# A change to a kernel

A Trainium2 kernel in raw Bass. Each change is traced through the code before it is run; then its result is given, and at the end why.

## The inputs

From the reference program:

~~~python
kernel_name = 'mk_flamingo_gated_d2_seqx_r4_b9a48d'
~~~

The reference program's inputs, by name, type and shape:

~~~text
x: float32 [16, 112, 256]
ctx_1024: float32 [16, 375, 256]
g_xattn: float32 [2]
g_ffn: float32 [2]
L0_xattn_Wq: float32 [16, 256, 16]
L0_xattn_bq: float32 [16, 16]
L0_xattn_Wk: float32 [16, 256, 16]
L0_xattn_bk: float32 [16, 16]
L0_xattn_Wv: float32 [16, 256, 16]
L0_xattn_bv: float32 [16, 16]
L0_xattn_Wo: float32 [256, 256]
L0_xattn_bo: float32 [256]
L0_ffn_router_w: float32 [256, 14]
L0_ffn_rms_w: float32 [14, 256]
L0_ffn_w1: float32 [14, 256, 512]
L0_ffn_w2: float32 [14, 512, 256]
L0_ffn_rms_w_s: float32 [2, 256]
L0_ffn_w1_s: float32 [2, 256, 512]
L0_ffn_w2_s: float32 [2, 512, 256]
L1_xattn_Wq: float32 [256, 256]
L1_xattn_bq: float32 [256]
L1_xattn_Wk: float32 [256, 256]
L1_xattn_bk: float32 [256]
L1_xattn_Wv: float32 [256, 256]
L1_xattn_bv: float32 [256]
L1_xattn_Wo: float32 [256, 256]
L1_xattn_bo: float32 [256]
L1_ffn_router_w: float32 [4, 256]
L1_ffn_rn_g: float32 [256]
L1_ffn_rn_b: float32 [256]
L1_ffn_w1: float32 [4, 256, 512]
L1_ffn_ln_g: float32 [4, 512]
L1_ffn_ln_b: float32 [4, 512]
L1_ffn_w2: float32 [4, 512, 256]
L1_ffn_on_g: float32 [256]
L1_ffn_on_b: float32 [256]
~~~

## The kernel

This version passes the check below. Parts that the changes do not touch are left out, as marked.

~~~python
from contextlib import ExitStack
import concourse.bass as bass
from concourse import mybir
ALU = mybir.AluOpType
ACT = mybir.ActivationFunctionType
AX = mybir.AxisListType.X
F32 = mybir.dt.float32
BF16 = mybir.dt.bfloat16
U32 = mybir.dt.uint32
P = 128
B, T, D = 16, 112, 256
S, SC, C = 375, 3, 125
# ... lines 13 to 77 left out
def l0_attention(nc, k, a, xd):
    with ExitStack() as ctx:
# ... lines 80 to 197 left out
        with nc.Block(no_gpsimd_drain=True) as block:
# ... lines 199 to 610 left out
            def _(dve):
# ... lines 612 to 671 left out
                def finish(b, g):
                    dve.wait_ge(o_full, b.b * NH + g + 1)
                    nc.vector.reciprocal(rden[:, g % 2, :], psO[:, :, DH]).then_inc(rden_done, 1)
                    dve.wait_ge(rden_done, b.b * NH + g + 1)
                    nc.vector.tensor_tensor(
                        attn[:, bass.ds(b.b, 1), g * QH * DH:(g + 1) * QH * DH].rearrange("p o (h d) -> p (o h) d", d=DH),
                        psO[:, :, 0:DH], rden[:, g % 2, :].unsqueeze(2).broadcast_to([T, QH, DH]), ALU.mult).then_inc(o_free, 1)
# ... lines 679 to 688 left out
                def emit(p, b, n, ws, x, l):
# ... lines 690 to 692 left out
                    for s in range(NJ):
# ... lines 694 to 703 left out
                        if row is not None and s % 2 == 1:
                            finish(row, g)
# ... lines 706 to 1362 left out
HB = B // 2
NB1 = (2 * HB * T - E1 - (2 * HB * T - E1) % P) // P + E1
MOST = -(-HB * T // P)
class Ready:
    def __init__(self, nc, k, ctx):
# ... lines 1368 to 1376 left out
        self.bexp = sb("bexp", [1, 2, NB1], mybir.dt.int32)
        self.trib = sb("trib", [T, 2, T], BF16)
        self.order, self.ones = sb("order", [T, E1], F32), sb("ones", [T, E1], F32)
        self.iota = sb("iota", [T, MOST + NB1], F32)
# ... lines 1381 to 1390 left out
        self.of, self.bexf = sb("of", [1, NB1, E1], F32), sb("bexf", [1, NB1], F32)
# ... lines 1392 to 1425 left out
def bases(nc, f, link, h):
# ... lines 1427 to 1432 left out
    link(ts(f.base[:], f.base[:], float(P), float(h * NB1 * P), ALU.mult, ALU.add))
# ... lines 1434 to 1440 left out
def block_experts(nc, f, link, h):
    link(nc.vector.tensor_tensor(f.of[:], f.iota[0:1, MOST:].unsqueeze(2).broadcast_to([1, NB1, E1]),
                                 f.incl[0:1].unsqueeze(1).broadcast_to([1, NB1, E1]), ALU.is_ge))
# ... lines 1444 to 1450 left out
def l1_attention(nc, k, a, yd, xd, f1, ahead):
    with ExitStack() as ctx:
# ... lines 1453 to 1495 left out
        iota_i = sb("iotai", [T, MOST + NB1], mybir.dt.int32)
# ... lines 1497 to 1528 left out
        with nc.Block(no_gpsimd_drain=True) as block:
# ... lines 1530 to 1555 left out
            def _(pool):
# ... lines 1557 to 1574 left out
                for i in range(FIRST, LAST):
# ... lines 1576 to 1591 left out
                    if i == 1:
                        nc.gpsimd.iota(iota_i[:, 0:MOST], pattern=[[P, MOST]], base=0, channel_multiplier=0).then_inc(iota_done, 1)
                        nc.gpsimd.iota(iota_i[:, MOST:], pattern=[[1, NB1]], base=0, channel_multiplier=0).then_inc(iota_done, 1)
# ... lines 1595 to 1905 left out
                    if i == RANK:
                        dve.wait_ge(rank_read, 1)
                        bases(nc, f1, link, 0)
                    if i == FIRST:
                        query_weights()
                    if i == -3:
                        value_weights()
                        x_low(0, X2, xt_hi, xt_lo)
                    if i == 0:
                        front(4)
                    if batch(i + 5) and i != -1:
                        front(i + 5)
                    if batch(i - 1):
                        b = i - 1
                        nc.vector.reciprocal(rden[:, b:b + 1], den[:, b:b + 1]).then_inc(rden_done, 1)
                        dve.wait_ge(y1_full, b + 1)
                        dve.wait_ge(rden_done, b + 1)
                        stt(k.xs[:, b, :], k.ps[:T, Y1, :D], rden[:, b:b + 1], k.xs[:, b, :], ALU.mult, ALU.add).then_inc(y1_used, 1)
                        dve.wait_ge(y1_used, b + 1)
                        nc.vector.bn_stats(stats3[:, b, :], k.xs[:, b, :]).then_inc(st3_done, 1)
                        dve.wait_ge(st3_done, b + 1)
                        nc.vector.bn_aggr(mv3[:, b, :], stats3[:, b, :]).then_inc(var3_done, 1)
                        if b % 2 == 1:
                            p = b // 2
                            dve.wait_ge(var3_done, b + 1)
                            ts(v3[:, two(p)], mv3[:, two(p), 1], LN_EPS, None, ALU.add).then_inc(v3_ready, 1)
                    if i % 2 == 0 and 0 < (i + 2) // 2 < NP:
                        x_low((i + 2) // 2, X2, xt_hi, xt_lo)
                    if i % 2 == 0 and pair((i - 4) // 2):
                        x_low((i - 4) // 2, X3, xt3_hi, xt3_lo)
                    if i == 2:
                        router()
                    if i == 4:
                        dve.wait_ge(iota_done, 2)
                        nc.vector.tensor_copy(f1.iota[:], iota_i[:]).then_inc(made, 1)
                        dve.wait_ge(tri_done, 2)
                        nc.vector.tensor_copy(f1.trib[:, 0, :], tri[:]).then_inc(made, 1)
                        nc.vector.memset(f1.trib[:, 1, :], 1.0).then_inc(made, 1)
                        nc.vector.memset(f1.Mb[:, HB, :], 0.0).then_inc(made, 1)
                        nc.vector.memset(f1.ones[:], 1.0).then_inc(made, 1)
                        for e in range(E1):
                            nc.vector.memset(f1.order[:, e:e + 1], float(E1 - e)).then_inc(made, 1)
                    if i == RANK:
                        places(nc, f1, link, 0).then_inc(pos_done, 1)
                    if i == RANK + 1:
                        block_experts(nc, f1, link, 0).then_inc(pos_done, 1)
                    if i == 8:
                        dve.wait_ge(vec_in, 64)
                        ts(f1.on[:], f1.on[:], k.tg_f[:T, 1:2], None, ALU.mult).then_inc(on_done, 1)
                dve.wait_ge(log_full, NP)
                nc.vector.tensor_copy(f1.logits[:, f1.half(1)], logits[:, f1.half(1), :]).then_inc(log_done, 1)
                dve.wait_ge(log_done, 2)
def l1_experts(nc, k, a, f1, xd, yd):
    with ExitStack() as ctx:
        sb = lambda name, shape, dt: k.sb("f1_" + name, shape, dt, ctx)
        sem = lambda name: k.sem("f1_" + name)
        w1, w2, ln, on = f1.w1, f1.w2, f1.ln, f1.on
        BLOCKS = 2 * NB1
        RING, AHEAD = 4, 6
        xg = sb("xg", [P, RING, D], F32)
        xgT = [sb(f"xgT{p}", [P, 2, KD, P], BF16) for p in ("hi", "lo")]
        stats, mv = sb("stats", [P, 2, 6], F32), sb("mv", [P, 2, 2], F32)
        std, rstd, shift, eps = (sb(n, [P, 2], F32) for n in ("std", "rstd", "shift", "eps"))
        warm = sb("warm", [P, 1], F32)
        z = sb("z", [P, 2, HID], F32)
        rf = sb("rf", [P, 2, HM, P], F32)
        rh, rl = sb("rh", [P, 2, HM, P], BF16), sb("rl", [P, 2, HM, P], BF16)
        yo = sb("yo", [P, 3, D], F32)
        yg = sb("yg", [T, 2, B, D], F32)
        acc = sb("acc", [T, B, D], F32)
        fstats, fmv = sb("fstats", [T, B, 6], F32), sb("fmv", [T, B, 2], F32)
        fstd, frstd = sb("fstd", [T, B], F32), sb("frstd", [T, B], F32)
        xg_in, y_st = [sem(f"xgin{i}") for i in range(RING)], [sem(f"yst{i}") for i in range(3)]
        yg_in = [sem(f"ygin{b}") for b in range(B)]
        (eps_set, x_full, x_hi, x_lo, up_full, st_done, var_done, std_done, rstd_done, shift_done, z_done, t_full, relu_done,
         r_hi, r_lo, y_full, y_out, exp_ready, exp_done, mb_done, rank_done, rank_read, pos_done, bexp_done, step,
         gates_done, beta_done, first_done, sum_done, fst_done, fvar_done, fstd_done, frstd_done, scale_done, x_done, stored, warmed) = (
            sem(s) for s in ("epsset", "xfull", "xhi", "xlo", "upfull", "st", "var", "std", "rstd", "shift", "z", "tfull",
                             "relu", "rhi", "rlo", "yfull", "yout", "expready", "exp", "mb", "rankdone", "rankread", "pos",
                             "bexp", "step", "gates", "beta", "first", "sum", "fst", "fvar", "fstd", "frstd", "scale",
# ... lines 1986 to 1998 stand in the diff
                def store(j):
                    sp.wait_ge(x_done, j + 1)
                    sp.dma_start(a["out"][j], k.xs[:, j, :]).then_inc(stored, 16)
                late = list(range(B))
                for b in range(BLOCKS + AHEAD):
                    if b < BLOCKS:
                        if b % NB1 == 0:
                            sp.wait_ge(k.dispatched, 16 * 2 * HB * (b // NB1 + 1))
                        if b >= RING:
                            sp.wait_ge(x_full, b - RING + 1)
                        sp.dma_start(xg[:, b % RING, :], xd[b * P:(b + 1) * P, :]).then_inc(xg_in[b % RING], 16)
                    d = b - AHEAD
                    if d >= 0:
                        sp.wait_ge(y_out, d + 1)
                        sp.dma_start(yd[d * P:(d + 1) * P, :], yo[:, d % 3, :]).then_inc(y_st[d % 3], 16)
                    if b >= STORE and (b - STORE) % 2 == 0:
                        store(late.pop(0))
                for j in late:
                    store(j)
                sp.wait_ge(stored, 16 * B)
            @block.tensor
            def _(pe):
                expert = {}
                def expert_of(s):
                    return pe.value_load(f1.bexp[0:1, s // NB1, s % NB1:s % NB1 + 1], min_val=0, max_val=E1 - 1)
                def turned(g):
                    pe.wait_ge(xg_in[g % RING], 16 * (g // RING + 1))
                    at_least(pe, x_lo, g - 1)
                    for t in range(KD):
                        last = nc.tensor.transpose(k.ps[:, 6 + g % 2, t * P:(t + 1) * P], xg[:, g % RING, t * P:(t + 1) * P], k.ident[:])
                    last.then_inc(x_full, 1)
                def up(s):
                    pe.wait_ge(x_lo, s + 1)
                    at_least(pe, z_done, s - 1)
                    e = expert[s]
                    three_products(nc, k.ps[:, s % 2, :], [(xgT[0][:, s % 2, t, :], xgT[1][:, s % 2, t, :]) for t in range(KD)],
                                   [tuple(w[:, bass.ds(e, 1), t, :].rearrange("p o n -> p (o n)") for w in w1)
                                    for t in range(KD)]).then_inc(up_full, 1)
                def turn_hidden(t):
                    pe.wait_ge(z_done, t + 1)
                    at_least(pe, relu_done, HM * (t - 1))
                    for m in range(HM):
                        last = nc.tensor.transpose(k.ps[:, 2 + t % 2, m * P:(m + 1) * P], z[:, t % 2, m * P:(m + 1) * P], k.ident[:])
                    last.then_inc(t_full, 1)
                def down(m):
                    pe.wait_ge(r_lo, m + 1)
                    at_least(pe, y_out, m - 1)
                    if m == 1:
                        pe.wait_ge(rank_read, 1)
                    e = expert.pop(m)
                    three_products(nc, k.ps[:, 4 + m % 2, 0:D], [(rh[:, m % 2, i, :], rl[:, m % 2, i, :]) for i in range(HM)],
                                   [tuple(w[:, bass.ds(e, 1), i, :].rearrange("p o n -> p (o n)") for w in w2)
                                    for i in range(HM)]).then_inc(y_full, 1)
                expert[0] = expert_of(0)
                for n in STEPS:
                    g, s, t, m = (block_at(n + d) for d in (2, 0, -1, -2))
                    if n == RANK:
                        pe.wait_ge(mb_done, 1)
                        rank_products(nc, f1, rank).then_inc(rank_done, 1)
                    if s is not None:
                        up(s)
                        if s + 1 < BLOCKS:
                            if s + 1 == NB1:
                                pe.wait_ge(bexp_done, 1)
                            expert[s + 1] = expert_of(s + 1)
                    if t is not None:
                        turn_hidden(t)
                    if g is not None:
                        turned(g)
                    if m is not None:
                        down(m)
            @block.scalar
            def _(act):
                act.wait_ge(eps_set, 1)
                def x_high(g):
                    act.wait_ge(x_full, g + 1)
                    at_least(act, up_full, g - 1)
                    nc.scalar.activation(xgT[0][:, g % 2], k.ps[:, 6 + g % 2, 0:KD * P].rearrange("p (t n) -> p t n", t=KD),
                                         ACT.Copy).then_inc(x_hi, 1)
                def deviation(s):
                    act.wait_ge(var_done, s + 1)
                    at_least(act, rstd_done, s - 1)
                    nc.scalar.activation(std[:, s % 2:s % 2 + 1], mv[:, s % 2, 1:2], ACT.Sqrt, bias=eps[:, 0:1]).then_inc(std_done, 1)
                def relu(t, e, chunks):
                    for i in chunks:
                        nc.scalar.activation(rf[:, t % 2, i, :], k.ps[:, 2 + t % 2, i * P:(i + 1) * P], ACT.Relu,
                                             bias=ln[:, 1, bass.ds(e, 1), i], scale=ln[:, 0, bass.ds(e, 1), i]).then_inc(relu_done, 1)
                def normed(s):
                    act.wait_ge(shift_done, s + 1)
                    at_least(act, t_full, s - 1)
                    nc.scalar.activation(z[:, s % 2, :], k.ps[:, s % 2, :], ACT.Identity, bias=shift[:, s % 2:s % 2 + 1],
                                         scale=rstd[:, s % 2:s % 2 + 1]).then_inc(z_done, 1)
                def first(j):
                    if j == 0:
                        act.wait_ge(gates_done, 1)
                    act.wait_ge(yg_in[j], 32)
                    nc.scalar.activation(acc[:, j, :], yg[:, 0, j, :], ACT.Copy, scale=f1.gate[:, 0, j:j + 1]).then_inc(first_done, 1)
                def last_deviation(j):
                    act.wait_ge(fvar_done, j + 1)
                    nc.scalar.activation(fstd[:, j:j + 1], fmv[:, j, 1:2], ACT.Sqrt, bias=eps[:T, 0:1]).then_inc(fstd_done, 1)
                act.wait_ge(exp_ready, 1)
                nc.scalar.activation(f1.EX[:], f1.L[:], ACT.Exp).then_inc(exp_done, 1)
                nc.scalar.activation(warm[:], eps[:, 0:1], ACT.Sqrt).then_inc(warmed, 1)
                for n in STEPS:
                    g, s, t = (block_at(n + d) for d in (2, 0, -1))
                    if t is not None:
                        if t == NB1:
                            act.wait_ge(bexp_done, 1)
                        e = act.value_load(f1.bexp[0:1, t // NB1, t % NB1:t % NB1 + 1], min_val=0, max_val=E1 - 1)
# ... lines 2108 to 2113 stand in the diff
                        relu(t, e, range(HM // 2, HM))
                    if s is not None:
                        normed(s)
                    if g is not None:
# ... lines 2118 to 2125 stand in the diff
                    if j > HB:
                        last_deviation(j - 1)
            @block.gpsimd
            def _(pool):
                rows = [(i, b) for b in range(HB, B) for i in range(2)]
                def low(t):
                    pool.wait_ge(r_hi, t + 1)
                    at_least(pool, y_full, t - 1)
                    nc.gpsimd.tensor_tensor(rl[:, t % 2], rf[:, t % 2], rh[:, t % 2], ALU.subtract).then_inc(r_lo, 1)
                def scatter(i, b):
                    nc.gpsimd.indirect_dma_start(
                        out=xd, out_offset=bass.IndirectOffsetOnAxis(f1.pos[:, i, b:b + 1], 0),
                        in_=k.xn[:, b, :], in_offset=None, bounds_check=NBLK * P - 1, oob_is_err=True).then_inc(k.dispatched, 16)
                def gather(j):
                    written = NB1 if j < HB else BLOCKS
                    for i in range(2):
                        nc.gpsimd.indirect_dma_start(
                            out=yg[:, i, j, :], out_offset=None, in_=yd[0:written * P, :],
                            in_offset=bass.IndirectOffsetOnAxis(f1.pos[:, i, j:j + 1], 0),
                            bounds_check=written * P - 1, oob_is_err=True).then_inc(yg_in[j], 16)
                def add_beta(j):
                    nc.gpsimd.tensor_tensor(k.xs[:, j, :], k.xs[:, j, :], on[:, 1, :], ALU.add).then_inc(beta_done, 1)
                plain = list(range(B))
                for n in STEPS:
                    t = block_at(n - 1)
                    if t is not None:
                        low(t)
                    if n == SCATTER:
                        pool.wait_ge(pos_done, 1)
                    if n >= SCATTER and rows:
                        scatter(*rows.pop(0))
                        scatter(*rows.pop(0))
                    elif plain and n >= 1:
                        add_beta(plain.pop(0))
                    if gathers_of(n) is not None:
                        j = gathers_of(n)
                        if j == 0:
                            for i in range(3):
                                pool.wait_ge(y_st[i], 16 * len(range(i, NB1, 3)))
                        gather(j)
                for i in range(3):
                    pool.wait_ge(y_st[i], 16 * len(range(i, BLOCKS, 3)))
                for j in range(HB, B):
                    gather(j)
            @block.vector
            def _(dve):
                link = linker(dve, step)
                tt, ts, stt = nc.vector.tensor_tensor, nc.vector.tensor_scalar, nc.vector.scalar_tensor_tensor
                nc.vector.memset(eps[:], LN_EPS).then_inc(eps_set, 1)
                def x_low(g):
                    dve.wait_ge(x_hi, g + 1)
                    tt(xgT[1][:, g % 2], k.ps[:, 6 + g % 2, 0:KD * P].rearrange("p (t n) -> p t n", t=KD), xgT[0][:, g % 2],
                       ALU.subtract).then_inc(x_lo, 1)
                def moments(s):
                    dve.wait_ge(up_full, s + 1)
                    nc.vector.bn_stats(stats[:, s % 2, :], k.ps[:, s % 2, :]).then_inc(st_done, 1)
# ... lines 2182 to 2187 stand in the diff
                    dve.wait_ge(rstd_done, s + 1)
                    stt(shift[:, s % 2:s % 2 + 1], mv[:, s % 2, 0:1], -1.0, rstd[:, s % 2:s % 2 + 1],
                        ALU.mult, ALU.mult).then_inc(shift_done, 1)
                def high(t):
                    dve.wait_ge(relu_done, HM * t + HM)
                    at_least(dve, y_full, t - 1)
                    nc.vector.tensor_copy(rh[:, t % 2], rf[:, t % 2]).then_inc(r_hi, 1)
                def out(m):
                    dve.wait_ge(y_full, m + 1)
                    if m >= 3:
                        dve.wait_ge(y_st[m % 3], 16 * (m // 3))
                    nc.vector.tensor_copy(yo[:, m % 3, :], k.ps[:, 4 + m % 2, 0:D]).then_inc(y_out, 1)
                def combine(j):
# ... lines 2201 to 2206 stand in the diff
                    nc.vector.bn_aggr(fmv[:, j, :], fstats[:, j, :]).then_inc(fvar_done, 1)
# ... lines 2208 to 2213 stand in the diff
                    dve.wait_ge(scale_done, j + 1)
                    dve.wait_ge(beta_done, j + 1)
                    stt(k.xs[:, j, :], acc[:, j, :], frstd[:, j:j + 1], k.xs[:, j, :], ALU.mult, ALU.add).then_inc(x_done, 1)
                shifted_logits(nc, k, f1, link, 1, f1.logits[:, f1.half(1)]).then_inc(exp_ready, 1)
                dve.wait_ge(exp_ready, 1)
                pick_first(nc, f1, link, 1)
                pick_second(nc, f1, link, 1).then_inc(mb_done, 1)
                for n in STEPS:
                    g, s, t, m = (block_at(n + d) for d in (2, 0, -1, -2))
                    if n == RANK:
                        dve.wait_ge(rank_done, 1)
# ... lines 2225 to 2230 stand in the diff
                        out(m)
                    if g is not None:
                        x_low(g)
                    if n == GATES:
                        dve.wait_ge(exp_done, 1)
                        gates(nc, f1, link).then_inc(gates_done, 1)
                        dve.wait_ge(gates_done, 1)
                    if n == PLACE:
                        dve.wait_ge(rank_read, 1)
# ... lines 2240 to 2254 stand in the diff
        @block.sync
        def _(sp):
            sp.dma_start(out.rearrange("b t d -> t b d"), k.xs[:]).then_inc(stored, 16)
            sp.wait_ge(stored, 16)
def build(nc, a, out, stages=4):
    a = dict(a, out=out)
    with ExitStack() as ctx:
        k = Core(nc, ctx)
        xd = nc.dram_tensor("f0_xd", (NBLK * P, D), F32, kind="Internal").ap()
        yd = nc.dram_tensor("f0_yd", (NBLK * P, D), F32, kind="Internal").ap()
        l0_attention(nc, k, a, xd)
        k.release()
        ahead = Ahead(nc, k, ctx)
        if stages >= 2:
            l0_experts(nc, k, a, xd, yd, k.filled, ahead)
            k.release()
        if stages >= 3:
            ahead.features(k, ctx, "a1_cT")
            f1 = Ready(nc, k, ctx)
            l1_attention(nc, k, a, yd, xd, f1, ahead)
            k.release()
        if stages >= 4:
            y1 = nc.dram_tensor("f1_yd", (2 * NB1 * P, D), F32, kind="Internal").ap()
            l1_experts(nc, k, a, f1, xd, y1)
        else:
            store(nc, k, out)
def kernel(**inputs):
    import numpy as np
    import concourse.bacc as bacc
    from concourse import mybir as m
    from concourse.bass_utils import run_bass_kernel_spmd
    keep = np.ascontiguousarray
    by_feature = lambda v: keep(np.reshape(v, (KD, P)).T)
    of = {n: np.asarray(v) for n, v in inputs.items()}
    a = {"x": of["x"], "ctx": of["ctx_1024"], "ctxT": np.transpose(of["ctx_1024"], (0, 2, 1)),
         "g_xattn": of["g_xattn"], "g_ffn": of["g_ffn"], "L1_Wk": of["L1_xattn_Wk"]}
    for n in ("Wq", "Wk", "Wv"):
        a["L0_" + n] = np.reshape(np.transpose(of["L0_xattn_" + n], (1, 0, 2)), (D, D))
    a["L0_Wo"] = of["L0_xattn_Wo"]
    for n in ("Wq", "Wv"):
        a["L1_" + n] = of["L1_xattn_" + n]
    a["L1_Wo"] = of["L1_xattn_Wo"].T
    for layer in ("L0", "L1"):
        for n in ("bq", "bk", "bv"):
            a[f"{layer}_{n}"] = by_feature(of[f"{layer}_xattn_{n}"])
        a[f"{layer}_bo"] = of[f"{layer}_xattn_bo"]
    for n in ("router_w", "w1", "w2", "w1_s", "w2_s"):
        a["F0_" + n] = of["L0_ffn_" + n]
    for n in ("rms_w", "rms_w_s"):
        v = of["L0_ffn_" + n]
        a["F0_" + n] = np.transpose(np.reshape(v, (v.shape[0], KD, P)), (2, 0, 1))
    for n in ("w1", "w2", "on_g", "on_b"):
        a["F1_" + n] = of["L1_ffn_" + n]
    a["F1_router_w"] = of["L1_ffn_router_w"].T
    for n in ("rn_g", "rn_b"):
        a["F1_" + n] = by_feature(of["L1_ffn_" + n])
    for n in ("ln_g", "ln_b"):
        a["F1_" + n] = np.transpose(np.reshape(of["L1_ffn_" + n], (E1, HM, P)), (2, 0, 1))
    a = {n: keep(v) for n, v in a.items()}
    nc = bacc.Bacc("TRN2", target_bir_lowering=False, num_devices=1)
    args = {n: nc.dram_tensor(n, v.shape, m.dt.from_np(v.dtype), kind="ExternalInput").ap() for n, v in a.items()}
    out = nc.dram_tensor("out", (B, T, D), m.dt.float32, kind="ExternalOutput").ap()
    build(nc, args, out)
    return run_bass_kernel_spmd(nc, [a], core_ids=[0]).results[0]["out"]
~~~

## The check

Each version is built for the chip and then run in the instruction-level simulator with its race detector on. The run must end, and the outputs must be finite and agree with the reference within bounds. A version can fail by a data race, a semaphore race, a deadlock, NaN or inf, wrong values, a read of memory that it has not written, or a refusal by the build. The simulator fills memory that was never written with NaN and refuses most reads of bytes that still belong to an earlier tile.

## Change 1, to the kernel above

~~~diff
--- before.py
+++ after.py
@@ -1986,13 +1986,14 @@
                              "x", "stored", "warmed"))
         rank = k.ps[:T, 5, D:D + (HB + 1) * E1].rearrange("p (b e) -> p b e", e=E1)
         block_at = lambda n: n if 0 <= n < BLOCKS else None
-        STEPS = range(-2, BLOCKS + 5)
+        STEPS = range(-2, BLOCKS + 6)
         GATES, RANK, PLACE, SCATTER = 0, 1, 2, 3
         GATHER, COMBINE = NB1 + 4, NB1 + 6
         gathers_of = lambda n: (n - GATHER) // 2 if n >= GATHER and (n - GATHER) % 2 == 0 and (n - GATHER) // 2 < HB else None
         first_of = lambda n: (n - COMBINE) // 2 if n >= COMBINE and (n - COMBINE) % 2 == 0 and (n - COMBINE) // 2 < HB else None
         second_of = lambda n: first_of(n - 1)
-        STORE = NB1 + 11
+        third_of = lambda n: first_of(n - 2)
+        STORE = NB1 + 12
         with nc.Block(no_gpsimd_drain=True) as block:
             @block.sync
             def _(sp):
@@ -2108,6 +2109,8 @@
                         act.wait_ge(t_full, t + 1)
                         at_least(act, r_lo, t - 1)
                         relu(t, e, range(0, HM // 2))
+                    if third_of(n) is not None:
+                        last_deviation(third_of(n))
                     if s is not None:
                         deviation(s)
                     if t is not None:
@@ -2118,8 +2121,6 @@
                         x_high(g)
                     if first_of(n) is not None:
                         first(first_of(n))
-                    if second_of(n) is not None:
-                        last_deviation(second_of(n))
                 for j in range(HB, B + 1):
                     if j < B:
                         first(j)
@@ -2182,6 +2183,7 @@
                     at_least(dve, std_done, s - 1)
                     dve.wait_ge(st_done, s + 1)
                     nc.vector.bn_aggr(mv[:, s % 2, :], stats[:, s % 2, :]).then_inc(var_done, 1)
+                def shifted(s):
                     dve.wait_ge(std_done, s + 1)
                     at_least(dve, z_done, s - 1)
                     nc.vector.reciprocal(rstd[:, s % 2:s % 2 + 1], std[:, s % 2:s % 2 + 1]).then_inc(rstd_done, 1)
@@ -2201,6 +2203,7 @@
                     dve.wait_ge(yg_in[j], 32)
                     dve.wait_ge(first_done, j + 1)
                     stt(acc[:, j, :], yg[:, 1, j, :], f1.gate[:, 1, j:j + 1], acc[:, j, :], ALU.mult, ALU.add).then_inc(sum_done, 1)
+                def sum_moments(j):
                     dve.wait_ge(sum_done, j + 1)
                     nc.vector.bn_stats(fstats[:, j, :], acc[:, j, :]).then_inc(fst_done, 1)
                     dve.wait_ge(fst_done, j + 1)
@@ -2208,6 +2211,7 @@
                 def finish(j):
                     dve.wait_ge(fvar_done, j + 1)
                     stt(acc[:, j, :], acc[:, j, :], fmv[:, j, 0:1], on[:, 0, :], ALU.subtract, ALU.mult).then_inc(scale_done, 1)
+                def add_normed(j):
                     dve.wait_ge(fstd_done, j + 1)
                     nc.vector.reciprocal(frstd[:, j:j + 1], fstd[:, j:j + 1]).then_inc(frstd_done, 1)
                     dve.wait_ge(frstd_done, j + 1)
@@ -2225,6 +2229,12 @@
                         nc.vector.tensor_copy(f1.rank[:], rank).then_inc(rank_read, 1)
                     if s is not None:
                         moments(s)
+                    if second_of(n) is not None:
+                        combine(second_of(n))
+                    if third_of(n) is not None:
+                        finish(third_of(n))
+                    if s is not None:
+                        shifted(s)
                     if t is not None:
                         high(t)
                     if m is not None:
@@ -2240,15 +2250,17 @@
                         bases(nc, f1, link, 1)
                         places(nc, f1, link, 1).then_inc(pos_done, 1)
                         block_experts(nc, f1, link, 1).then_inc(bexp_done, 1)
-                    if first_of(n) is not None:
-                        combine(first_of(n))
                     if second_of(n) is not None:
-                        finish(second_of(n))
+                        sum_moments(second_of(n))
+                    if third_of(n) is not None:
+                        add_normed(third_of(n))
                 for j in range(HB, B + 1):
                     if j < B:
                         combine(j)
+                        sum_moments(j)
                     if j > HB:
                         finish(j - 1)
+                        add_normed(j - 1)
 def store(nc, k, out):
     stored = k.sem("stored")
     with nc.Block(no_gpsimd_drain=True) as block:
~~~

### Trace

1. The diff, in its order.
   - `STEPS` ends one trip later, `third_of(n) = first_of(n - 2)` is new, and `STORE` goes from `NB1 + 11` to `NB1 + 12`.
   - scalar: `last_deviation` (reads `fmv`, writes `fstd`, waits `fvar_done`, increments `fstd_done`) moves from the end of the `second_of` trip to between the first half of `relu` and `deviation(s)` in the `third_of` trip.
   - vector: `moments` is cut before `wait_ge(std_done, s + 1)`, and the rest is `shifted` (`rstd`, `shift`).
   - vector: `combine` is split into `combine` (`acc`, `sum_done`) and `sum_moments` (`fstats`, `fmv`).
   - vector: `finish` is split into `finish` (`acc`, `scale_done`) and `add_normed` (`frstd`, `k.xs`, `x_done`).
   - vector loop: `combine(second_of)` and `finish(third_of)` go between `moments` and `shifted`. `sum_moments(second_of)` and `add_normed(third_of)` go at the end. The tail calls all four.

2. Trip counts. With 2·HB·T = 1792 = 14·128 and a small `E1`, `NB1` = 13 + E1 and `BLOCKS` = 26 + 2·E1. The definition of `E1` is left out. `first_of` gives j = 0..7 at n = NB1+6..NB1+20, so `third_of(n) = 7` falls at NB1+22. The last trip is BLOCKS+5 = NB1+18+E1, so E1 ≥ 4 is needed. The old loop needed `second_of` = 7 at NB1+21 with last trip NB1+17+E1, which is the same condition. Without it `finish(7)` would never be called, x_done would end one short of 16, and `store(15)` would hang. The old code passes, so E1 ≥ 4 holds. The numbers below take E1 = 4: NB1 = 17, BLOCKS = 34, trips -2..39, `first_of` at 23, 25..37, `second_of` at 24..38, `third_of` at 25..39. A larger E1 only adds trips.

3. Does `combine(0)`, now in front of `shifted(24)`, block the vector queue? It waits `yg_in[0] >= 32` and `first_done >= 1`. The scalar queue issues `first(0)` at the end of trip 23, after `normed(23)` (needs `shifted(23)`, vector trip 23) and `x_high(25)` (needs `turned(25)`, tensor trip 23). The gathers come in pool trip 21, after `low(20)`, which needs `high(20)` from vector trip 21. They wait on `y_st` for blocks 0..16. Block 16 is stored by sync at b = 22 after `out(16)`, vector trip 18. Nothing in that chain needs vector trip 24 beyond `moments`. Closed by `first(first_of(n))` standing one scalar trip earlier.

4. Scalar trip 25: `relu` first half of t = 24, then `last_deviation(0)` waits `fvar_done >= 1`. That comes from `sum_moments(0)` at the end of vector trip 24. What does that end need?
   - `shifted(24)` needs `deviation(24)`: scalar trip 24.
   - `high(23)` needs both `relu` halves: scalar trip 24.
   - `out(22)` needs `down(22)`: tensor trip 24, with `low(22)` from pool trip 23.
   - `x_low(26)` needs `x_high(26)`: scalar trip 24.

   All precede scalar trip 25, so there is no cycle.

5. Vector trip 25: `moments(25)`, no combine, `finish(0)` on `fvar_done >= 1` (already earned by its own queue), then `shifted(25)` waits `std_done >= 26`. Scalar reaches `deviation(25)` after `last_deviation(0)`, which needs only trip 24. `add_normed(0)` waits `fstd_done >= 1`, satisfied before `deviation(25)`, and `beta_done >= 1`. Pool calls `add_beta` at n = 1, 2 and, after scatters in 3..10, at 11..24, so all 16 exist by trip 24. Trip 39: `finish(7)` and `add_normed(7)` meet scalar `last_deviation(7)`, which stands outside `if t is not None` and runs though t is None. Closed.

6. Is `mv` safe with the split? `bn_aggr` for s writes `mv[:, s % 2, :]`. The scalar reader of s-2 is closed by `at_least(dve, std_done, s - 1)`. The vector reader of s-2 is the `shift` instruction in `shifted(s-2)`, two trips earlier on the same in-order queue. `shifted(s-1)` also waits `at_least(dve, z_done, s - 2)`, and `z_done` s-2 covers only `normed(s-3)`.

7. The last point of step 6 is not the useful one. `moments(s)` first waits `up_full >= s + 1`, and `up(s)` waits `z_done >= s - 1`, meaning `normed(s-2)` is complete. That waited `shift_done >= s - 1`, so the reader of `mv` is complete too. This chain orders it by semaphore. `rstd` and `shift` are rewritten only after `at_least(dve, z_done, s - 1)`, still at the head of `shifted`. `shifted`'s own read of `mv` follows `std_done >= s + 1`, which the scalar engine earned after `var_done >= s + 1`.

8. `acc[:, j, :]` has four vector accesses and one scalar write. The Trainium skill's page "VectorE: DVE Perf Modes" warns that consecutive vector instructions do not make a read after write safe without a semaphore.
   - scalar write, then `combine`: `first_done >= j + 1`.
   - `combine`, then `bn_stats`: `dve.wait_ge(sum_done, j + 1)` heads `sum_moments`.
   - `bn_stats`, then the write in `finish`: `fst_done`, then `fvar_done >= j + 1`.
   - `finish`, then the last `stt`: `scale_done >= j + 1`, printed in `add_normed`.

   `fmv` is read by `finish` and by the scalar engine, both after `fvar_done`. `frstd` is read after `frstd_done`. Can another j meet these waits early? Each counter rises by one in j order, and j+1 starts its combine one trip after finish(j). Each threshold is therefore met only by its own j.

9. PSUM: the inserted `combine` and `finish` read and write SBUF only (`acc`, `yg`, `gate`, `fmv`, `on`). `moments(s)` still reads bank s % 2 after `up_full`. `up(s+2)` rewrites that bank only after `z_done >= s + 1`, and `normed(s)` followed `shift_done`, which follows `bn_stats`. No bank pair gains an overlap.

10. Sync: `STORE` = 29, so b = 29, 31..39 store j = 0..5, six stores as before. At b = 29, `x_done >= 1` comes at the end of vector trip 25, whose loads reach g = 27, issued at b = 27. Its `out(23)` needs the `yo` store of block 20, issued at b = 26. In general b = 29 + 2j waits on trip 25 + 2j, which needs loads up to 27 + 2j. At b = 39, block 33 is stored to `yd` before `store(5)`, so the pool's final `y_st` waits for 34 blocks can be met. Under the old `STORE` = 28, `x_done` 1 from trip 25 would have been tighter; the constant moves with the pipeline.

11. Tail: scalar does `first(8)`, then `first(9)`, `last_deviation(8)`, and so on. Vector does `combine(8)`, `sum_moments(8)`, then `combine(9)`, `sum_moments(9)`, `finish(8)`, `add_normed(8)`. `last_deviation(8)` needs `fvar_done >= 9`, earned before `combine(9)`. At j = 16 only `finish(15)` and `add_normed(15)` remain, matched by `last_deviation(15)`. The count reaches `x_done` = 16.

12. The register `e` is loaded once per scalar trip and used on both sides of `last_deviation`, which loads no register. Operands, dtypes and buffers are unchanged, so legality and space do not move. Arithmetic per j is the same, so the values are too.

13. Weighing: no fault was found. The riskiest placement is the scalar wait on `fvar_done` ahead of `deviation(s)`, since vector `shifted(s)` waits on that deviation. It is closed because `sum_moments(second_of(n))` earns that count one vector trip earlier. The riskiest memory access is `finish` rewriting `acc`, closed by `dve.wait_ge(fvar_done, j + 1)`. The forecast is that the version passes.

Verdict before the run: it passes the check (chance of passing: 93 in 100).

### Result

The version passed the check.

## Why change 1 passed

A near version deadlocked:

~~~text
DeadlockException: Deadlock detected!
simulate(): machine quiescent with 6 timeline(s) still parked — deadlock:
  Core 0: DVE waits for ACT, ACT waits for DVE.
  The program has branches, so an instruction said to be still to come may never run.
  Core 0: DVE is stuck at I-20881 (TensorScalarPtr, kernel.py:2204): f1_first (Sem158) is 0 and must be >= 1. ACT I-19291 (Activation, kernel.py:2095) would add 1, but comes 5 instructions after I-19284, where ACT is stuck; 15 more instructions would add to it.
[cut]
~~~

From that version to this one (the hunks that bear on the fault; 5 others are left out):

~~~diff
--- before.py
+++ after.py
@@ -2229,8 +2230,8 @@
                     if s is not None:
                         moments(s)
-                    if first_of(n) is not None:
-                        combine(first_of(n))
                     if second_of(n) is not None:
-                        finish(second_of(n))
+                        combine(second_of(n))
+                    if third_of(n) is not None:
+                        finish(third_of(n))
                     if s is not None:
                         shifted(s)
~~~

The change is riskiest where a wait from the output stage stands in front of `shifted(s)`, because the scalar queue cannot pass `normed(s)` until `shift_done` rises. `combine(second_of(n))` keeps this right. `combine(0)` waits `first_done >= 1`, and `first(first_of(n))` issued that instruction at the end of the scalar queue's previous trip.

The near version had `combine(first_of(n))` in that place. In the trip with j = 0 the vector queue waits on `dve.wait_ge(first_done, j + 1)` before it reaches `shifted(s)`. The scalar queue reaches `first(0)` only after `act.wait_ge(shift_done, s + 1)` in `normed(s)` of the same trip. The message fits this cycle: DVE is stuck at a TensorScalarPtr because `f1_first` is 0. The ACT activation that would add 1 comes five instructions after the stuck I-19284. The message does not describe I-19284; it is likely `normed(s)`. The "15 more" are the other values of j.

The passing kernel before the change called `combine(first_of(n))` at the end of the vector trip, after the shift had been issued. The deciding rule comes from the code: each queue runs in order, and a wait may not stand before the work that its producer needs.

On a chip. No chip run of this version is shown, and a pass in the simulator leaves that open.

The trace in hindsight. The forecast was right. Step 3 decided it: it puts `first(0)` one scalar trip before `combine(0)`. Steps 4 and 5 close the opposite wait, on `fvar_done` ahead of `deviation(s)`.

One statement in step 8 is too wide: "j+1 starts its combine one trip after finish(j)". That holds in the loop, but in the tail `combine(9)` is issued before `finish(8)`, as step 11 itself lists. The conclusion survives, since each counter still rises in j order.

Step 2 infers E1 ≥ 4 from the earlier pass because the definition is left out; the recount agrees. Its account of the failure without `finish(7)` is wrong in one detail: `frstd_done` would be one short too, so the vector queue would already hang in the tail at `dve.wait_ge(frstd_done, j + 1)` for j = 8, with `x_done` at 7, and not only `store(15)`. The condition on E1 is unaffected. The trip numbers in steps 3 to 5 and 10 use the example E1 = 4. The simulator pass settles the doubts about deadlock and store order in the checker.

Step 13 ranks the scalar wait as riskiest; the near run broke at the `first_done` wait of step 3.

To carry over. When a stage is moved ahead of work on an in-order queue, find the producer of each wait it carries and check that this producer does not itself stand behind that same work in the other queue's trip. If it does, shift the stage by one trip and recount the last trip.
